# A change to a kernel

A Trainium2 kernel in Tile for eight cores. Each change is traced through the code before it is run; then its result is given, and at the end why.

## The inputs

From the reference program:

~~~python
kernel_name = 'mk_recurrent_d1_jaxref_r8_0c49fc'
~~~

The reference program's inputs, by name, type and shape, before any split over the cores:

~~~text
L0_attn_x: bfloat16 [2, 512, 512]
L0_attn_wq_a: bfloat16 [192, 512]
L0_attn_q_norm_w: bfloat16 [192]
L0_attn_wq_b: bfloat16 [6144, 192]
L0_attn_wkv_a: bfloat16 [128, 512]
L0_attn_kv_norm_w: bfloat16 [64]
L0_attn_wkv_b: bfloat16 [8192, 64]
L0_attn_wo: bfloat16 [512, 4096]
L0_ffn_W_base: bfloat16 [512, 512]
L0_ffn_b_base: bfloat16 [512]
L0_ffn_W_router: bfloat16 [8, 512]
L0_ffn_lora_A: bfloat16 [8, 16, 512]
L0_ffn_lora_B: bfloat16 [8, 512, 16]
~~~

## The kernel

This version passes the check below. Parts that the changes do not touch are left out, as marked.

~~~python
import random
import ml_dtypes
import numpy as np
from concourse import bass, mybir
from concourse.libnrt import (TRN2_NUM_CORES_PER_NODE, PhysicalAddress, get_dma_mask_from_physical,
                              logical_to_physical_core_id)
BF = mybir.dt.bfloat16
F32 = mybir.dt.float32
ALU = mybir.AluOpType
ACTF = mybir.ActivationFunctionType
AX = mybir.AxisListType
NEG = -1.0e30
SCALE = float(192.0 ** -0.5)
def input_shard_spec():
    g = ("core_b", "hbm")
    h = ("core_b", "hbm", "core_a")
    return {
        "L0_attn_x": ("core_a", g, None),
        "L0_attn_wq_b": (h, None),
        "L0_attn_wkv_b": (h, None),
        "L0_attn_wo": (None, h),
    }
def xfer(mask, dpa, sem, src, dst):
    return bass.RemoteDMATransfer(dma_engine_mask=mask, srcs=[src],
                                  dsts=[bass.Dst(dst, rid=dpa.rid, pnc=dpa.pnc, write_sem=sem)])
def consts():
    bf = ml_dtypes.bfloat16
    freqs = (1.0 / 10000.0 ** (np.arange(0, 64, 2, dtype=np.float32) / 64)).astype(np.float32)
    ang = np.outer(np.arange(512, dtype=np.float32), freqs).astype(np.float32)
    cos, sin = np.cos(ang), np.sin(ang)
    cosT = np.tile(np.repeat(cos.T, 2, 0), (2, 1))
    sinT = np.tile(np.stack([-sin.T, sin.T], 1).reshape(64, 512), (2, 1))
    rope_k = np.concatenate([np.repeat(cos, 2, 1), -sin, sin], 1).reshape(512, 128).astype(bf)
    return np.concatenate([cosT, sinT], 1).astype(bf), rope_k
class Plan:
    HOP = {"PE": 0.20, "ACT": 0.16, "DVE": 0.16, "POOL": 0.12, "X": 0.0, "OUT": 0.0}
    GATED = ("PE", "ACT", "DVE")
    def __init__(self, free, slots):
        self.free, self.slots, self.tasks = dict(free), dict(slots), []
    def buf(self, tag):
        return {"tag": tag, "users": [], "tile": None, "held": False}
    def add(self, engines, rank, deps, fn, bufs=(), lag=0.0, hold=0.0, gate=False):
        t = {"eng": list(engines.items()), "rank": rank, "deps": [d for d in deps if d is not None], "fn": fn, "bufs": bufs, "lag": lag, "hold": hold,
             "n": len(self.tasks), "gate": gate, "end": None, "by": None}
        for b in bufs:
            b["users"].append(t)
        self.tasks.append(t)
        return t
    def at(self, time):
        return {"end": time, "by": "X", "lag": 0.0, "n": None}
    def prepare(self):
        tasks = self.tasks
        self.deps = [[d["n"] for d in t["deps"] if d["n"] is not None] for t in tasks]
        self.base = [max([d["end"] for d in t["deps"] if d["n"] is None], default=0.0) for t in tasks]
# ... lines 55 to 58 left out
        bufs = []
# ... lines 60 to 63 left out
        self.bufs = bufs
        index = {id(b): k for k, b in enumerate(bufs)}
        self.tb = [[index[id(b)] for b in t["bufs"]] for t in tasks]
# ... lines 67 to 159 left out
def kernel(tc, ins, outs):
    nc = tc.nc
    NODE = TRN2_NUM_CORES_PER_NODE
    POOL = mybir.EngineType.Pool
# ... lines 164 to 166 left out
    wo, W_base, b_base = ins["L0_attn_wo"], ins["L0_ffn_W_base"], ins["L0_ffn_b_base"]
    W_router, lora_A, lora_B = ins["L0_ffn_W_router"], ins["L0_ffn_lora_A"], ins["L0_ffn_lora_B"]
# ... lines 169 to 172 left out
    with tc.sbuf_pool(name="sb", bufs=1) as sb, tc.sbuf_pool(name="wk", bufs=3) as wk, \
            tc.psum_pool(name="ps", bufs=2) as ps:
        T = lambda shape, dt, name: sb.tile(shape, dt, name=name)
        xs = T([128, 512], BF, "xs")
        wqa = T([96, 2, 512], BF, "wqa")
        wkva = T([128, 512], BF, "wkva")
        wla = T([128, 512], BF, "wla")
        wr = T([8, 512], BF, "wr")
        ropek = T([128, 128], BF, "ropek")
        kvw = T([128, 64], BF, "kvw")
        qnw_b = T([96, 2], BF, "qnw_b")
        mask = T([128, 128], BF, "mask")
        wkvs = T([128, 4, 2, 64], BF, "wkvs")
        wnope = T([128, 4, 192], BF, "wnope")
        wpe = T([128, 2, 192], BF, "wpe")
        rope = T([128, 1024], BF, "rope")
        won = T([128, 4, 512], BF, "won")
        wb = T([128, 4, 512], BF, "wb")
        lb = T([128, 4, 8, 16], BF, "lb")
        bB = T([128, 512], BF, "bB")
        nc.sync.dma_start(out=xs[:], in_=x[:, :])
        nc.sync.dma_start(out=wqa[:], in_=wq_a[:, :].rearrange("(k p) d -> p k d", p=96))
        nc.sync.dma_start(out=wkva[:], in_=wkv_a[:, :])
        pid = nc.sync.partition_id()
        tokblk = nc.sync.snap((pid % 4) * 128)
        nc.sync.dma_start(out=ropek[:], in_=ropek_d[bass.ds(tokblk, 128), :])
        nc.sync.dma_start(out=kvw[:], in_=kv_norm_w[:].partition_broadcast(128))
        nc.sync.dma_start(out=wla[:], in_=lora_A[:, :, :].rearrange("e r d -> (e r) d"))
        nc.sync.dma_start(out=wr[:], in_=W_router[:, :])
        nc.sync.dma_start(out=wkvs[:], in_=wkv_b[:, :].rearrange("(h d) c -> d h c", d=128).rearrange("d (h two) c -> d h two c", two=2))
        wqv = wq_b[:, :].rearrange("(h d) r -> d h r", d=192)
        nc.sync.dma_start(out=wnope[:], in_=wqv[0:128])
        nc.sync.dma_start(out=qnw_b[:], in_=q_norm_w[:].rearrange("(k p) -> p k", p=96))
        wqp = wq_b[:, :].rearrange("(p two d) r -> two d p r", two=2, d=192)
        nc.sync.dma_start(out=wpe[0:64], in_=wqp[0, 128:192])
        nc.sync.dma_start(out=wpe[64:128], in_=wqp[1, 128:192])
        nc.sync.dma_start(out=rope[:], in_=rope_d[:, :])
        def late_loads():
            nc.vector.memset(won[0:1, 0, 0:1], 0.0)
            nc.sync.dma_start(out=won[:], in_=wo[:, :].rearrange("(n p) v -> p n v", p=128))
        def ffn_loads():
            nc.scalar.copy(wb[0:1, 0, 0:1], ones[0:1, 0:1])
            nc.scalar.copy(lb[0:1, :, 0, 0:1], ones[0:1, 0:4].unsqueeze(2))
            nc.scalar.copy(bB[0:1, 0:1], ones[0:1, 0:1])
            nc.sync.dma_start(out=wb[:], in_=W_base[:, :].rearrange("(n p) d -> p n d", p=128))
            for n in range(4):
                nc.sync.dma_start(out=lb[:, n], in_=lora_B[:, n * 128:(n + 1) * 128, :].rearrange("e o r -> o e r"))
            nc.sync.dma_start(out=bB[:], in_=b_base[:].partition_broadcast(128))
        cosT, sinT = rope[:, 0:512], rope[:, 512:1024]
        wkn = lambda h: wkvs[:, h, 0, :]
        wv = lambda h: wkvs[:, h, 1, :]
        ones = T([128, 128], BF, "ones")
        ident = T([128, 128], BF, "ident")
        mhalf = T([128, 2], F32, "mhalf")
        tri = T([128, 128], BF, "tri")
        QTs = T([96, 2, 128], BF, "QTs")
# ... lines 229 to 231 left out
        nc.vector.memset(KCs[:, 192:194], 1.0)
        with tc.manual_schedule(engines={POOL}):
            nc.gpsimd.memset(ones[:], 1.0)
            nc.gpsimd.affine_select(ident[:], ones[:], pattern=[[-1, 128]], base=0, channel_multiplier=1,
                                    compare_op=ALU.is_equal, fill=0.0)
            nc.gpsimd.memset(mhalf[:], -0.5)
            nc.gpsimd.affine_select(tri[:], ones[:], pattern=[[1, 128]], base=0, channel_multiplier=-1,
                                    compare_op=ALU.is_ge, fill=0.0)
        QTa = T([96, 4, 2, 128], BF, "QTa")
        KCa = T([128, 4, 194], BF, "KCa")
        gxr = T([128, 4, 2, 128], BF, "gxr")
        W1b = T([96, 2, 2, 256], BF, "W1b")
        wvob = T([128, 2, 512], BF, "wvob")
        rec = [T([128, 4, 128], BF, f"rec{i}") for i in range(4)]
        fin = [T([128, 2, 512], BF, f"fin{i}") for i in range(4)]
        with tc.manual_schedule(engines={POOL}):
            nc.gpsimd.memset(mask[:], 0.0)
            nc.gpsimd.affine_select(mask[:], mask[:], pattern=[[-1, 128]], base=0, channel_multiplier=1,
                                    compare_op=ALU.is_ge, fill=NEG)
        def F(shape, dt):
            return ps.tile(shape, dt, name="F", tag="F", bufs=1)
        def S():
            return ps.tile([128, 512], F32, name="S", tag="S", bufs=4)
        sems_n = 13
        cc_cm = tc.collective(replica_groups=[list(range(8))],
                              shared_outs=[QTa[:], KCa[:], gxr[:], W1b[:], wvob[:]] + [r[:] for r in rec] + [f[:] for f in fin], sems=sems_n)
        with cc_cm as cc:
            sQ, sK, sG = cc.sems[0:3]
            srec, sfin = cc.sems[3:7], cc.sems[7:11]
            sW, sV = cc.sems[11:13]
            def arms():
                for arm in tc.SwitchCoreId([POOL], n=512):
                    me = arm.logical % 8
                    base = arm.logical - me
                    phys = lambda r: logical_to_physical_core_id((base + r) % NODE, arm.node_id_4, trn_type="TRN2")
                    yield arm, me, phys
            def to_group(sem, src, dst):
                for arm, me, phys in arms():
                    cc.remote_dma_fused([xfer(0xF << (4 * d), PhysicalAddress.from_phys(phys(me - me % 4 + d)), sem.sem,
                                              src(d), dst(me % 4)) for d in range(4)])
            def to_partner(sem, src, dst):
                for arm, me, phys in arms():
                    mate = phys((me + 4) % 8)
                    full = get_dma_mask_from_physical(phys(me), mate)
                    bits = [k for k in range(16) if (full >> k) & 1][:8]
                    assert len(bits) == 8
                    cc.remote_dma_fused([xfer(sum(1 << k for k in bits), PhysicalAddress.from_phys(mate), sem.sem, src, dst)])
            st = T([128, 6], F32, "st")
            mv = T([128, 2], F32, "mv")
            nmean = T([128, 1], F32, "nmean")
            ve = T([128, 1], F32, "ve")
            eps = T([128, 1], F32, "eps")
            rstd = T([128, 1], F32, "rstd")
            xc = T([128, 512], BF, "xc")
            xT = T([128, 4, 128], BF, "xT")
            xcT = T([128, 4, 128], BF, "xcT")
            wc = [T([128, 320], BF, f"wc{k}") for k in range(4)]
            wcl = T([128, 4, 136], BF, "wcl")
            jq = T([128, 192], BF, "jq")
            ss = T([128, 2], F32, "ss")
            kt = T([128, 64], BF, "kt")
            t1 = T([128, 64], F32, "t1")
            t2 = T([128, 32, 2], F32, "t2")
            rr = T([128, 2], F32, "rr")
            qn = T([128, 192], BF, "qn")
# ... lines 297 to 300 left out
            def absorb_k():
                pa = S()
                for k in range(2):
                    for h in range(4):
                        nc.tensor.matmul(pa[0:96, k * 256 + h * 64:k * 256 + h * 64 + 64], lhsT=wnope[:, h, k * 96:(k + 1) * 96],
                                         rhs=wkn(h), start=True, stop=True)
                return pa
            def absorb_pe():
                pb = ps.tile([128, 2, 2, 128], F32, name="PT", tag="PT", bufs=1)
                for k in range(2):
                    for p in range(2):
                        nc.tensor.matmul(pb[0:96, k, p, :], lhsT=wpe[:, p, k * 96:(k + 1) * 96], rhs=ident[:], start=True, stop=True)
                return pb
            def put_k(pa):
                for k in range(2):
                    nc.vector.tensor_scalar(W1[:, k, :, 0:128], pa[0:96, k * 256:k * 256 + 256].rearrange("p (a b) -> p a b", a=2),
                                            qnw[:, k:k + 1], None, op0=ALU.mult)
            def put_pe(k, pb):
                nc.scalar.mul(W1[:, k, :, 128:256], pb[0:96, k], qnw[:, k:k + 1])
            with tc.manual_schedule(engines={mybir.EngineType.PE, mybir.EngineType.Activation, mybir.EngineType.DVE, POOL}):
                pw_ = ps.tile([128, 256], F32, name="O", tag="O", bufs=2)
# ... lines 322 to 326 left out
                nc.vector.tensor_scalar(ve[:], mv[:, 1:2], 1e-5, None, op0=ALU.add)
                nc.gpsimd.tensor_tensor(rstd[:], ve[:], mhalf[:, 0:1], op=ALU.pow)
                nc.vector.tensor_scalar(nmean[:], mv[:, 0:1], -1.0, None, op0=ALU.mult)
                nc.vector.tensor_scalar(eps[:], ve[:], 1e-6, None, op0=ALU.mult)
                def fill(n, cols=256):
                    for _ in range(n):
                        nc.tensor.matmul(pw_[:, 0:cols], lhsT=wrm[:, 0:128], rhs=wrm[:, 0:cols], start=True, stop=True)
                pts = [ps.tile([128, 320], BF, name="S", tag="S", bufs=4) for k in range(4)]
                for group in (rows[0:2], rows[2:3]):
                    for k in range(4):
                        for src, c0, n in group:
                            nc.tensor.transpose(pts[k][:, c0:c0 + n], src[:, k * 128:(k + 1) * 128], ident[0:n, 0:n])
                px = F([128, 4, 128], BF)
                for k in range(4):
                    nc.tensor.transpose(px[:, k, :], xc[:, k * 128:(k + 1) * 128], ident[:])
                for k in range(4):
                    if k % 2:
                        nc.scalar.copy(wc[k][:], pts[k][:])
                    else:
                        nc.vector.tensor_copy(wc[k][:], pts[k][:])
                nc.vector.tensor_copy(xcT[:], px[:])
                fill(2)
                pr, pv = S()[:, 0:192], S()[:, 0:128]
                for k in range(4):
                    nc.tensor.matmul(pr, lhsT=xcT[:, k, :], rhs=wc[k][:, 0:192], start=(k == 0), stop=(k == 3))
                for k in range(4):
                    nc.tensor.matmul(pv, lhsT=xcT[:, k, :], rhs=wc[k][:, 192:320], start=(k == 0), stop=(k == 3))
                ptl = ps.tile([128, 4, 136], BF, name="PT", tag="PT", bufs=1)
                for k in range(4):
                    nc.tensor.transpose(ptl[:, k, 0:128], wla[:, k * 128:(k + 1) * 128], ident[:])
                    nc.tensor.transpose(ptl[:, k, 128:136], wr[:, k * 128:(k + 1) * 128], ident[0:8, 0:8])
                fill(4)
                nc.scalar.activation(jq[:], pr, ACTF.Square, scale=float(192 ** -0.5), accum_out=ss[:, 0:1])
                nc.scalar.activation(jq[:, 0:64], pv[:, 0:64], ACTF.Square, scale=0.125, accum_out=ss[:, 1:2])
                for k in range(2):
                    nc.vector.tensor_scalar(rr[:, k:k + 1], ss[:, k:k + 1], eps[:], None, op0=ALU.add)
                    nc.gpsimd.tensor_tensor(rr[:, k:k + 1], rr[:, k:k + 1], mhalf[:, 0:1], op=ALU.pow)
                pe = pv[:, 64:128].rearrange("p (i two) -> p two i", two=2)
                nc.vector.scalar_tensor_tensor(t1[:], pv[:, 64:128], rstd[:], ropek[:, 0:64], op0=ALU.mult, op1=ALU.mult)
                nc.vector.scalar_tensor_tensor(t2[:, :, 0], pe[:, 1, :], rstd[:], ropek[:, 64:96], op0=ALU.mult, op1=ALU.mult)
                nc.vector.scalar_tensor_tensor(t2[:, :, 1], pe[:, 0, :], rstd[:], ropek[:, 96:128], op0=ALU.mult, op1=ALU.mult)
                nc.vector.tensor_scalar(qn[:], pr, rr[:, 0:1], None, op0=ALU.mult)
                nc.vector.scalar_tensor_tensor(KCs[:, 128:192], pv[:, 0:64], rr[:, 1:2], kvw[:], op0=ALU.mult, op1=ALU.mult)
# ... lines 370 to 401 left out
                PEC = 0.000513
                def ptile(b, shape, dt):
                    b["tile"] = ps.tile(shape, dt, name=b["tag"], tag=b["tag"], bufs={"S": 4, "PT": 1, "O": 2, "F": 1}[b["tag"]])
                    return b["tile"]
                def engine(e):
                    return {"DVE": nc.vector, "POOL": nc.gpsimd}[e]
                def copy(e, out, in_):
                    nc.scalar.copy(out, in_) if e == "ACT" else engine(e).tensor_copy(out, in_)
                xQ, xK = g.at(11.65), g.at(11.65)
                cc.wait_inc(sQ, 8, acquire=[QTa[:]])
                cc.wait_inc(sK, 8, acquire=[KCa[:]])
                t_k = g.add({"DVE": 0.78}, -100, [], lambda e: put_k(pa))
                g.add({"ACT": 0.6}, -97, [], lambda e: ffn_loads())
                t_w = g.add({"POOL": 1.0}, -98, [t_k],
                            lambda e: (to_partner(sW, W1[:].rearrange("p a b c -> p (a b c)"), W1b[:].rearrange("p a b c -> p (a b c)")),
                                       cc.wait_inc(sW, 8, acquire=[W1b[:]])), lag=1.8)
                wvo = T([128, 2, 512], BF, "wvo")
                wots = [T([128, 2, 512], BF, f"wot{p}") for p in range(2)]
                tv = []
                for p in range(2):
                    bt, bw = g.buf("PT"), g.buf("F")
                    def wo_t(e, p=p, bt=bt):
                        pt = ptile(bt, [128, 2, 512], BF)
                        for q in range(2):
                            for n in range(4):
                                h = 2 * p + q
                                nc.tensor.transpose(pt[:, q, n * 128:(n + 1) * 128], won[:, n, h * 128:(h + 1) * 128], ident[:])
                    def wo_m(e, p=p, bw=bw):
                        pw = ptile(bw, [128, 512], F32)
                        for q in range(2):
                            nc.tensor.matmul(pw[q * 64:(q + 1) * 64, :], lhsT=wv(2 * p + q), rhs=wots[p][:, q, :], start=True, stop=True)
                    a = g.add({"PE": 0.53}, 1.15 + p, [g.at(13.2)], wo_t, bufs=[bt])
                    b = g.add({"DVE": 0.6, "ACT": 0.904}, 1.16 + p, [a], lambda e, p=p, bt=bt: copy(e, wots[p][:], bt["tile"][:]), bufs=[bt])
                    c = g.add({"PE": 0.75}, 2.5 + p, [b], wo_m, bufs=[bw])
                    tv.append(g.add({"DVE": 0.6, "ACT": 0.478}, 2.6 + p, [c], lambda e, p=p, bw=bw: copy(e, wvo[:, p, :], bw["tile"][:]), bufs=[bw]))
                t_v = g.add({"POOL": 1.0}, 5, tv + [t_w],
                            lambda e: (to_partner(sV, wvo[:].rearrange("p a b -> p (a b)"), wvob[:].rearrange("p a b -> p (a b)")),
                                       cc.wait_inc(sV, 8, acquire=[wvob[:]])), lag=1.8)
                qT = [T([128, 2, 512], BF, f"qT{p}") for p in range(4)]
                q_ready = {}
                def query(p, rank, src):
                    parts = {}
                    for o in (1, 0):
                        b = g.buf("S")
                        def mm(e, o=o, b=b):
                            dst = ptile(b, [128, 512], F32)
                            for k in range(2):
                                nc.tensor.matmul(dst[:].rearrange("p (a b) -> p a b", a=4),
                                                 lhsT=(W1 if p < 2 else W1b)[:, k, p % 2, o * 128:(o + 1) * 128],
                                                 rhs=QTa[:, :, k, :], start=(k == 0), stop=(k == 1))
                        parts[o] = (g.add({"PE": 1024 * PEC}, rank + 0.01 * (o or 3), src, mm, bufs=[b]), b)
                    yb, ys, ty, tz = (T([128, 512], BF, f"{n}{p}") for n in ("yb", "ys", "ty", "tz"))
                    by = parts[1][1]
                    cy = g.add({"ACT": 0.478, "DVE": 0.6}, rank + 0.1, [parts[1][0]], lambda e: copy(e, yb[:], by["tile"][:]), bufs=[by])
                    sh = g.add({"DVE": 0.335}, rank + 0.1, [cy], lambda e: nc.vector.stream_shuffle(
                        ys[:].bitcast(mybir.dt.int32), yb[:].bitcast(mybir.dt.int32), [k ^ 1 for k in range(32)]))
                    ry = g.add({"DVE": 0.335}, rank + 0.11, [cy], lambda e: nc.vector.tensor_tensor(ty[:], yb[:], cosT, op=ALU.mult))
                    rz = g.add({"DVE": 0.335}, rank + 0.12, [sh], lambda e: nc.vector.tensor_tensor(tz[:], ys[:], sinT, op=ALU.mult))
                    bx = parts[0][1]
                    for q in range(2):
                        lo, hi = q * 64, q * 64 + 64
                        cx = g.add({"ACT": 0.478, "DVE": 0.6}, rank + 0.2 + 0.01 * q, [parts[0][0]],
                                   lambda e, q=q, lo=lo, hi=hi: copy(e, qT[p][0:64, q, :], bx["tile"][lo:hi, :]), bufs=[bx])
                        ad = g.add({"DVE": 0.335}, rank + 0.2 + 0.01 * q, [ry, rz],
                                   lambda e, q=q, lo=lo, hi=hi: engine(e).tensor_tensor(qT[p][64:128, q, :], ty[lo:hi, :], tz[lo:hi, :], op=ALU.add))
                        q_ready[2 * p + q] = [cx, ad]
                part = [T([128, 512], BF, f"part{i}") for i in range(4)]
                sec = T([128, 4, 128], BF, "sec")
                gx = T([128, 4, 2, 128], BF, "gx")
                pv_done, pos = {}, {}
                state = {"rank": 0.0}
                def unit(i, heads):
                    r = state["rank"]
                    state["rank"] += 1.0
                    nb, n = i + 1, len(heads)
                    nk = nb * 128
                    bs, bt = g.buf("S"), g.buf("PT")
                    nm = T([128, n], F32, f"nm{i}_{heads[0]}")
                    P = wk.tile([128, n, nk], BF, name="P", bufs=5)
                    PT = wk.tile([128, n, nb, 128], BF, name="PTs", bufs=4)
                    def f_s(e):
                        s = ptile(bs, [128, 512], F32)
                        for a, h in enumerate(heads):
                            o = a * nk
                            nc.tensor.matmul(s[:, o:o + nk].rearrange("p (a b) -> p a b", a=nb), lhsT=qT[h // 2][:, h % 2, i * 128:(i + 1) * 128],
                                             rhs=KCa[:, 0:nb, 0:128], start=True, stop=False)
                            nc.tensor.matmul(s[:, o + i * 128:o + nk], lhsT=ident[:], rhs=mask[:], start=False, stop=True)
                    def f_max(e):
                        nc.vector.tensor_reduce(nm[:], bs["tile"][:, 0:n * nk].rearrange("p (a b) -> p a b", a=n), axis=AX.X, op=ALU.max, negate=True)
                    def f_exp(e):
                        for a in range(n):
                            nc.scalar.activation(P[:, a, :], bs["tile"][:, a * nk:(a + 1) * nk], ACTF.Exp, bias=nm[:, a:a + 1], scale=1.0)
                    def f_t(e):
                        pt = ptile(bt, [128, n, nb, 128], BF)
                        for a in range(n):
                            for t in range(nb):
                                nc.tensor.transpose(pt[:, a, t, :], P[:, a, t * 128:(t + 1) * 128], ident[:])
                    def f_pv(e):
                        for a, h in enumerate(heads):
                            if pos[i, h // 4]["tile"] is None:
                                ptile(pos[i, h // 4], [128, 4, 65], F32)
                            O = pos[i, h // 4]["tile"]
                            for t in range(nb):
                                nc.tensor.matmul(O[:, h % 4, :], lhsT=PT[:, a, t, :], rhs=KCa[:, t, 128:193], start=(t == 0), stop=(t == i))
                    need = sum((q_ready[h] for h in heads), []) + [xK]
                    a1 = g.add({"PE": n * (nk + 128) * PEC}, r + 0.5, need, f_s, bufs=[bs])
                    a2 = g.add({"DVE": n * nk / 960 + 0.07}, r + 0.4, [a1], f_max, bufs=[bs])
                    a3 = g.add({"ACT": n * (nk * 0.000833 + 0.146)}, r + 0.3, [a2], f_exp, bufs=[bs])
                    a4 = g.add({"PE": n * nk * PEC}, r + 0.2, [a3], f_t, bufs=[bt])
                    a5 = g.add({"DVE": n * nk * 0.00052 + 0.07, "ACT": n * nk * 0.000833 + 0.055}, r + 0.1, [a4],
                               lambda e: copy(e, PT[:], bt["tile"][:]), bufs=[bt])
                    grp = heads[0] // 4
                    if (i, grp) not in pos:
                        pos[i, grp] = g.buf("O")
                    a6 = g.add({"PE": n * nb * 65 * PEC}, r, [a5], f_pv, bufs=[pos[i, grp]])
                    pv_done.setdefault((i, grp), []).append(a6)
                    return r
                def unit_t(i, heads):
# ... lines 520 to 523 left out
                    PT = wk.tile([128, nb, n, 128], BF, name=f"PX{n}", bufs=4)
# ... lines 525 to 529 left out
                        def f_s(e, ts=ts, bs=bs):
                            s = ptile(bs, [128, 512], F32)
                            for a, t in enumerate(ts):
                                for c in range(0, n, 2):
                                    o = (a * n + c) * 128
                                    dst = s[:, o:o + 256].rearrange("p (a b) -> p a b", a=2)
                                    nc.tensor.matmul(dst, lhsT=KCa[:, t, 0:128], rhs=qT[heads[c] // 2][:, :, i * 128:(i + 1) * 128],
                                                     start=True, stop=True)
                        def f_exp(e, ts=ts, bs=bs):
                            m = len(ts) * n * 128
                            nc.scalar.activation(PT[:, ts[0]:ts[-1] + 1].rearrange("p a b c -> p (a b c)"), bs["tile"][:, 0:m], ACTF.Exp)
# ... lines 541 to 543 left out
                    def f_cut(e):
                        if e == "DVE":
                            nc.vector.tensor_tensor(PT[:, i], PT[:, i], tri[:].unsqueeze(1).to_broadcast([128, n, 128]), op=ALU.mult)
                        else:
                            nc.gpsimd.affine_select(PT[:, i], PT[:, i], pattern=[[0, n], [1, 128]], base=0, channel_multiplier=-1,
                                                    compare_op=ALU.is_ge, fill=0.0)
                    done.append(g.add({"DVE": n * 128 * 0.00052 + 0.07, "POOL": n * 128 * 0.00186}, r + 0.2, [done[-1]], f_cut))
                    def f_pv(e):
                        for a, h in enumerate(heads):
                            if pos[i, h // 4]["tile"] is None:
                                ptile(pos[i, h // 4], [128, 4, 65], F32)
                            O = pos[i, h // 4]["tile"]
                            for t in range(nb):
                                nc.tensor.matmul(O[:, h % 4, :], lhsT=PT[:, t, a, :], rhs=KCa[:, t, 128:193], start=(t == 0), stop=(t == i))
# ... lines 558 to 563 left out
                RI = T([128, 4, 2, 4], F32, "RI")
# ... lines 565 to 577 left out
                    def test(e):
                        ri = RI[:, lo:lo + len(blocks)].rearrange("p a b c -> p (a b c)")
                        nc.vector.tensor_scalar(cl[:], ri, 1e-30, 1e30, op0=ALU.max, op1=ALU.min)
                        nc.vector.scalar_tensor_tensor(cl[:], cl[:], 1.0, ri, op0=ALU.mult, op1=ALU.is_equal, accum_out=goodb[:])
                    a = g.add({"DVE": 0.45}, r, sum((normed[i] for i in blocks), []), test)
                    a = g.add({"PE": 0.1}, r, [a], lambda e: nc.tensor.matmul(ptile(b, [128, 512], F32)[0:1, 0:1], lhsT=goodb[:], rhs=ones[:, 0:1],
                                                                          start=True, stop=True), bufs=[b])
                    a = g.add({"DVE": 0.1}, r, [a], lambda e: nc.vector.tensor_copy(flag[:], b["tile"][0:1, 0:1]), bufs=[b])
                    return g.add({"PE": 0.1}, r, [a] + [parted[i] for i in blocks] + [t_v], lambda e: fallback(blocks, flag), bufs=[bf_], hold=0.5, gate=True)
                def fallback(blocks, flag):
                    v = nc.values_load(flag[0:1, 0:1], engines=[mybir.EngineType.PE, mybir.EngineType.Activation, mybir.EngineType.DVE])
                    f = lambda shape, dt: ps.tile(shape, dt, name="F", tag="F", bufs=1)
# ... lines 590 to 617 left out
                def finish_block(i, r):
                    oT = T([128, 4, 128], BF, f"oT{i}")
                    es = []
                    for grp in range(2):
# ... lines 622 to 624 left out
                        def norm(e, bo=bo, ri=ri, on=on):
                            nc.vector.reciprocal(ri, bo["tile"][:, :, 64])
                            nc.vector.tensor_tensor(on[:], bo["tile"][:, :, 0:64], ri.unsqueeze(2).to_broadcast([128, 4, 64]), op=ALU.mult)
                        def tr(e, on=on, bf_=bf_):
                            po = ptile(bf_, [128, 2, 128], BF)
                            for a in range(2):
                                nc.tensor.transpose(po[:, a, :], on[:, 2 * a:2 * a + 2, :].rearrange("p a b -> p (a b)"), ident[:])
                        rr_ = r[grp] - 0.5
                        n1 = g.add({"DVE": 0.55}, rr_, pv_done[i, grp], norm, bufs=[bo])
                        normed.setdefault(i, []).append(n1)
                        n2 = g.add({"PE": 0.132}, rr_, [n1], tr, bufs=[bf_])
                        es.append(g.add({"ACT": 0.264, "DVE": 0.198}, rr_, [n2],
                                        lambda e, grp=grp, bf_=bf_: copy(e, oT[:, 2 * grp:2 * grp + 2, :], bf_["tile"][:]), bufs=[bf_]))
                    bp = g.buf("S")
                    def proj(e):
                        pp = ptile(bp, [128, 512], F32)
                        for a in range(4):
                            nc.tensor.matmul(pp[:], lhsT=oT[:, a, :], rhs=(wvo if a < 2 else wvob)[:, a % 2, :], start=(a == 0), stop=(a == 3))
                    p1 = g.add({"PE": 4 * 512 * PEC}, r[1], es + [t_v], proj, bufs=[bp])
                    p2 = g.add({"ACT": 0.478, "DVE": 0.6}, r[1], [p1], lambda e: copy(e, part[i][:], bp["tile"][:]), bufs=[bp])
                    parted[i] = p2
                    def send(e):
                        to_group(srec[i], lambda d: part[i][:, d * 128:(d + 1) * 128], lambda m: rec[i][:, m, :])
                        cc.wait_inc(srec[i], 16, acquire=[rec[i][:]])
                    return lambda dep: g.add({"POOL": 1.0}, r[1], [p2, dep], send, lag=1.2)
                def ffn(rt, r):
                    wbt = T([128, 4, 512], BF, "wbt")
                    lbt = T([128, 512], BF, "lbt")
                    late = g.at(18.0)
                    ev = []
                    for k in range(5):
                        b = g.buf("PT")
                        def tr(e, k=k, b=b):
                            pt = ptile(b, [128, 512], BF)
                            for n in range(4):
                                src = wb[:, n, k * 128:(k + 1) * 128] if k < 4 else lb[:, n].rearrange("o e r -> o (e r)")
                                nc.tensor.transpose(pt[:, n * 128:(n + 1) * 128], src, ident[:])
                        def evac(e, k=k, b=b):
                            if k < 4:
                                copy(e, wbt[:, k, :], b["tile"][:])
                            else:
                                nc.scalar.mul(lbt[:], b["tile"][:], 2.0)
                        a = g.add({"PE": 512 * PEC}, r + 0.1 * k, [late], tr, bufs=[b])
                        ev.append(g.add({"ACT": 0.478, "DVE": 0.335} if k < 4 else {"ACT": 0.478}, r + 0.1 * k, [a], evac, bufs=[b]))
                    bx, bl = g.buf("PT"), g.buf("PT")
                    lg = T([128, 8], F32, "lg")
                    cs8 = T([128, 8], F32, "cs8")
                    mx = T([128, 8], F32, "mx")
                    ng = T([128, 1], F32, "ng")
                    ex = T([128, 8], F32, "ex")
                    me = T([128, 8], F32, "me")
                    dn = T([128, 1], F32, "dn")
                    rd = T([128, 1], F32, "rd")
                    hw = T([128, 128], BF, "hw")
                    hwT = T([128, 128], BF, "hwT")
                    def xtr(e):
                        px = ptile(bx, [128, 4, 128], BF)
                        for k in range(4):
                            nc.tensor.transpose(px[:, k, :], xs[:, k * 128:(k + 1) * 128], ident[:])
                    def logits(e):
                        pl = ptile(bl, [128, 2, 8], F32)
                        for k in range(4):
                            nc.tensor.matmul(pl[:, 0, :], lhsT=ones[:], rhs=wcl[:, k, 128:136], start=(k == 0), stop=(k == 3))
                        for k in range(4):
                            nc.tensor.matmul(pl[:, 1, :], lhsT=xT[:, k, :], rhs=wcl[:, k, 128:136], start=(k == 0), stop=(k == 3))
                    def top(e):
                        pl = bl["tile"]
                        nc.vector.tensor_copy(cs8[:], pl[:, 0, :])
                        nc.vector.scalar_tensor_tensor(lg[:], cs8[:], nmean[:], pl[:, 1, :], op0=ALU.mult, op1=ALU.add)
                        nc.vector.max(mx[:], lg[:])
                        nc.vector.tensor_scalar(ng[:], mx[:, 0:1], rstd[:], -1.0, op0=ALU.mult, op1=ALU.mult)
                    def gate(e):
                        nc.vector.scalar_tensor_tensor(me[:], lg[:], mx[:, 1:2], ex[:], op0=ALU.is_ge, op1=ALU.mult, accum_out=dn[:])
                        nc.vector.reciprocal(rd[:], dn[:])
                        nc.vector.scalar_tensor_tensor(hw[:].rearrange("p (e r) -> p e r", e=8), lh[:].rearrange("p (e r) -> p e r", e=8), rd[:],
                                                       me[:].unsqueeze(2).to_broadcast([128, 8, 16]), op0=ALU.mult, op1=ALU.mult)
                    a = g.add({"PE": 0.27}, rt, [], xtr, bufs=[bx])
                    a = g.add({"ACT": 0.478, "DVE": 0.335}, rt, [a], lambda e: copy(e, xT[:], bx["tile"][:]), bufs=[bx])
                    a = g.add({"PE": 0.3}, rt, [a], logits, bufs=[bl])
                    a = g.add({"DVE": 0.6}, rt, [a], top, bufs=[bl])
                    a = g.add({"ACT": 0.29}, rt, [a], lambda e: nc.scalar.activation(ex[:], lg[:], ACTF.Exp, bias=ng[:], scale=rstd[:]))
                    a = g.add({"DVE": 0.7}, rt, [a], gate)
                    bh = g.buf("PT")
                    a = g.add({"PE": 0.07}, rt, [a], lambda e: nc.tensor.transpose(ptile(bh, [128, 128], BF)[:], hw[:], ident[:]), bufs=[bh])
                    hwt = g.add({"ACT": 0.16, "DVE": 0.132}, rt, [a], lambda e: copy(e, hwT[:], bh["tile"][:]), bufs=[bh])
                    bg = g.buf("PT")
                    z = T([128, 512], F32, "z")
                    th = T([128, 512], F32, "th")
                    def base(e):
                        pg = ptile(bg, [128, 512], F32)
                        for k in range(4):
                            nc.tensor.matmul(pg[:], lhsT=xcT[:, k, :], rhs=wbt[:, k, :], start=(k == 0), stop=False)
                        nc.tensor.matmul(pg[:], lhsT=hwT[:], rhs=lbt[:], start=False, stop=True)
                    def out_g(e):
                        nc.vector.scalar_tensor_tensor(gx[:, :, 0, :], th[:].rearrange("p (d c) -> p d c", d=4), 1.0,
                                                       z[:].rearrange("p (d c) -> p d c", d=4), op0=ALU.add, op1=ALU.mult)
                    a = g.add({"PE": 5 * 512 * PEC}, r + 1, ev + [hwt], base, bufs=[bg])
                    a = g.add({"DVE": 0.6}, r + 1, [a], lambda e: nc.vector.scalar_tensor_tensor(z[:], bg["tile"][:], rstd[:], bB[:], op0=ALU.mult, op1=ALU.add), bufs=[bg])
                    a = g.add({"ACT": 0.52}, r + 1, [a], lambda e: nc.scalar.activation(th[:], z[:], ACTF.Tanh, scale=0.5))
                    a = g.add({"DVE": 0.6}, r + 1, [a], out_g)
                    c = g.add({"POOL": 0.55}, r, [], lambda e: nc.gpsimd.tensor_copy(gx[:, :, 1, :], xs[:].rearrange("p (d c) -> p d c", d=4)))
                    def send(e):
                        to_group(sG, lambda d: gx[:, d].rearrange("p a b -> p (a b)"), lambda m: gxr[:, m].rearrange("p a b -> p (a b)"))
                        cc.wait_inc(sG, 16, acquire=[gxr[:]])
                    return g.add({"POOL": 1.0}, r + 1, [a, c], send, lag=1.2)
                def to_rank0(blocks, sem, last):
                    for arm, me, phys in arms():
                        full = get_dma_mask_from_physical(phys(me), phys(0))
                        w = 2 if len(blocks) > 1 else 4
                        bits = [k for k in range(16) if (full >> k) & 1][-w * len(blocks):]
                        cc.remote_dma_fused([xfer(sum(1 << k for k in bits[w * n:w * n + w]), PhysicalAddress.from_phys(phys(0)),
                                                  sem.sem, sec[:, i, :], fin[i][:, me // 4, me % 4 * 128:me % 4 * 128 + 128])
                                             for n, i in enumerate(blocks)])
                        if me == 0 and last:
                            for n, done in enumerate(groups):
                                cc.wait_inc(sfin[n], 32 if len(done) == 1 else 16 * len(done), acquire=[fin[i][:] for i in done])
                def combine(i, r, deps):
                    tb = T([128, 128], F32, f"tb{i}")
                    b = g.buf("S")
                    def total(e):
                        t = ptile(b, [128, 512], F32)
                        for m in range(4):
                            nc.tensor.matmul(t[:, 0:128], lhsT=ident[:], rhs=rec[i][:, m, :], start=(m == 0), stop=(m == 3))
                    def f(e):
                        nc.vector.scalar_tensor_tensor(tb[:], b["tile"][:, 0:128], 0.5, gxr[:, i, 0, :], op0=ALU.mult, op1=ALU.mult)
                        nc.vector.tensor_tensor(sec[:, i, :], tb[:], gxr[:, i, 1, :], op=ALU.add)
                    a = g.add({"PE": 512 * PEC}, r, deps, total, bufs=[b])
                    return g.add({"DVE": 0.54}, r, [a], f)
                query(0, 0.0, [t_k, xQ])
                query(1, 1.0, [t_k, xQ])
                rs = []
                for p in range(4):
                    if p in (1, 2):
                        query(1 + p, state["rank"] + 0.9, [t_w])
                    rs.append(unit_t(3, [2 * p, 2 * p + 1]))
                t_g = ffn(1.12, rs[1] + 0.95)
                send3 = finish_block(3, [rs[1] + 1, rs[3] + 1])
# ... lines 762 to 790 left out
~~~

## The check

Each version is built for the chip and then run in the instruction-level simulator with its race detector on. The run must end, and the outputs must be finite and agree with the reference within bounds. A version can fail by a data race, a semaphore race, a deadlock, NaN or inf, wrong values, a read of memory that it has not written, or a refusal by the build. The simulator fills memory that was never written with NaN and refuses most reads of bytes that still belong to an earlier tile. Tile gives a tile its slot at its first write; tiles of one tag take their slots in the order in which the code first writes them, while other ready work may be reordered; a deadlock over slots is found when the kernel is built.

## Change 1, to the kernel above

~~~diff
--- before.py
+++ after.py
@@ -19,6 +19,9 @@
         "L0_attn_wq_b": (h, None),
         "L0_attn_wkv_b": (h, None),
         "L0_attn_wo": (None, h),
+        "L0_ffn_W_base": (g, None),
+        "L0_ffn_b_base": (g,),
+        "L0_ffn_lora_B": (None, g, None),
     }
 def xfer(mask, dpa, sem, src, dst):
     return bass.RemoteDMATransfer(dma_engine_mask=mask, srcs=[src],
@@ -187,9 +190,9 @@
         wpe = T([128, 2, 192], BF, "wpe")
         rope = T([128, 1024], BF, "rope")
         won = T([128, 4, 512], BF, "won")
-        wb = T([128, 4, 512], BF, "wb")
-        lb = T([128, 4, 8, 16], BF, "lb")
-        bB = T([128, 512], BF, "bB")
+        wb = T([128, 512], BF, "wb")
+        lb = T([128, 8, 16], BF, "lb")
+        bB = T([128, 128], BF, "bB")
         nc.sync.dma_start(out=xs[:], in_=x[:, :])
         nc.sync.dma_start(out=wqa[:], in_=wq_a[:, :].rearrange("(k p) d -> p k d", p=96))
         nc.sync.dma_start(out=wkva[:], in_=wkv_a[:, :])
@@ -211,12 +214,11 @@
             nc.vector.memset(won[0:1, 0, 0:1], 0.0)
             nc.sync.dma_start(out=won[:], in_=wo[:, :].rearrange("(n p) v -> p n v", p=128))
         def ffn_loads():
-            nc.scalar.copy(wb[0:1, 0, 0:1], ones[0:1, 0:1])
-            nc.scalar.copy(lb[0:1, :, 0, 0:1], ones[0:1, 0:4].unsqueeze(2))
+            nc.scalar.copy(wb[0:1, 0:1], ones[0:1, 0:1])
+            nc.scalar.copy(lb[0:1, 0, 0:1], ones[0:1, 0:1])
             nc.scalar.copy(bB[0:1, 0:1], ones[0:1, 0:1])
-            nc.sync.dma_start(out=wb[:], in_=W_base[:, :].rearrange("(n p) d -> p n d", p=128))
-            for n in range(4):
-                nc.sync.dma_start(out=lb[:, n], in_=lora_B[:, n * 128:(n + 1) * 128, :].rearrange("e o r -> o e r"))
+            nc.sync.dma_start(out=wb[:], in_=W_base[:, :])
+            nc.sync.dma_start(out=lb[:], in_=lora_B[:, :, :].rearrange("e o r -> o e r"))
             nc.sync.dma_start(out=bB[:], in_=b_base[:].partition_broadcast(128))
         cosT, sinT = rope[:, 0:512], rope[:, 512:1024]
         wkn = lambda h: wkvs[:, h, 0, :]
@@ -239,7 +241,8 @@
                                     compare_op=ALU.is_ge, fill=0.0)
         QTa = T([96, 4, 2, 128], BF, "QTa")
         KCa = T([128, 4, 194], BF, "KCa")
-        gxr = T([128, 4, 2, 128], BF, "gxr")
+        xhr = T([128, 4, 321], mybir.dt.int32, "xhr")
+        xres = T([128, 4, 128], BF, "xres")
         W1b = T([96, 2, 2, 256], BF, "W1b")
         wvob = T([128, 2, 512], BF, "wvob")
         rec = [T([128, 4, 128], BF, f"rec{i}") for i in range(4)]
@@ -254,7 +257,7 @@
             return ps.tile([128, 512], F32, name="S", tag="S", bufs=4)
         sems_n = 13
         cc_cm = tc.collective(replica_groups=[list(range(8))],
-                              shared_outs=[QTa[:], KCa[:], gxr[:], W1b[:], wvob[:]] + [r[:] for r in rec] + [f[:] for f in fin], sems=sems_n)
+                              shared_outs=[QTa[:], KCa[:], xhr[:], xres[:], W1b[:], wvob[:]] + [r[:] for r in rec] + [f[:] for f in fin], sems=sems_n)
         with cc_cm as cc:
             sQ, sK, sG = cc.sems[0:3]
             srec, sfin = cc.sems[3:7], cc.sems[7:11]
@@ -284,7 +287,9 @@
             rstd = T([128, 1], F32, "rstd")
             xc = T([128, 512], BF, "xc")
             xT = T([128, 4, 128], BF, "xT")
-            xcT = T([128, 4, 128], BF, "xcT")
+            xh = T([128, 321], mybir.dt.int32, "xh")
+            xcT = xh[:, 0:256].bitcast(BF).rearrange("p (k t) -> p k t", k=4)
+            hwT = xh[:, 256:320].bitcast(BF)
             wc = [T([128, 320], BF, f"wc{k}") for k in range(4)]
             wcl = T([128, 4, 136], BF, "wcl")
             jq = T([128, 192], BF, "jq")
@@ -344,7 +349,7 @@
                         nc.scalar.copy(wc[k][:], pts[k][:])
                     else:
                         nc.vector.tensor_copy(wc[k][:], pts[k][:])
-                nc.vector.tensor_copy(xcT[:], px[:])
+                nc.vector.tensor_copy(xcT, px[:])
                 fill(2)
                 pr, pv = S()[:, 0:192], S()[:, 0:128]
                 for k in range(4):
@@ -467,7 +472,7 @@
                         q_ready[2 * p + q] = [cx, ad]
                 part = [T([128, 512], BF, f"part{i}") for i in range(4)]
                 sec = T([128, 4, 128], BF, "sec")
-                gx = T([128, 4, 2, 128], BF, "gx")
+                gl = T([128, 4, 128], BF, "gl")
                 pv_done, pos = {}, {}
                 state = {"rank": 0.0}
                 def unit(i, heads):
@@ -648,24 +653,21 @@
                         cc.wait_inc(srec[i], 16, acquire=[rec[i][:]])
                     return lambda dep: g.add({"POOL": 1.0}, r[1], [p2, dep], send, lag=1.2)
                 def ffn(rt, r):
-                    wbt = T([128, 4, 512], BF, "wbt")
-                    lbt = T([128, 512], BF, "lbt")
-                    late = g.at(18.0)
-                    ev = []
-                    for k in range(5):
-                        b = g.buf("PT")
-                        def tr(e, k=k, b=b):
-                            pt = ptile(b, [128, 512], BF)
-                            for n in range(4):
-                                src = wb[:, n, k * 128:(k + 1) * 128] if k < 4 else lb[:, n].rearrange("o e r -> o (e r)")
-                                nc.tensor.transpose(pt[:, n * 128:(n + 1) * 128], src, ident[:])
-                        def evac(e, k=k, b=b):
-                            if k < 4:
-                                copy(e, wbt[:, k, :], b["tile"][:])
-                            else:
-                                nc.scalar.mul(lbt[:], b["tile"][:], 2.0)
-                        a = g.add({"PE": 512 * PEC}, r + 0.1 * k, [late], tr, bufs=[b])
-                        ev.append(g.add({"ACT": 0.478, "DVE": 0.335} if k < 4 else {"ACT": 0.478}, r + 0.1 * k, [a], evac, bufs=[b]))
+                    wbt = T([128, 4, 128], BF, "wbt")
+                    lbt = T([128, 128], BF, "lbt")
+                    bt = g.buf("PT")
+                    def wtr(e):
+                        pt = ptile(bt, [128, 5, 128], BF)
+                        for k in range(5):
+                            nc.tensor.transpose(pt[:, k, :], wb[:, k * 128:(k + 1) * 128] if k < 4 else lb[:].rearrange("o e r -> o (e r)"), ident[:])
+                    def lev(e):
+                        if e == "ACT":
+                            nc.scalar.mul(lbt[:], bt["tile"][:, 4, :], 2.0)
+                        else:
+                            nc.vector.tensor_scalar(lbt[:], bt["tile"][:, 4, :], 2.0, None, op0=ALU.mult)
+                    a = g.add({"PE": 640 * PEC}, r, [g.at(17.0)], wtr, bufs=[bt])
+                    ev = [g.add({"ACT": 0.478, "DVE": 0.335}, r, [a], lambda e: copy(e, wbt[:], bt["tile"][:, 0:4, :]), bufs=[bt]),
+                          g.add({"ACT": 0.16, "DVE": 0.132}, r + 0.01, [a], lev, bufs=[bt])]
                     bx, bl = g.buf("PT"), g.buf("PT")
                     lg = T([128, 8], F32, "lg")
                     cs8 = T([128, 8], F32, "cs8")
@@ -676,7 +678,6 @@
                     dn = T([128, 1], F32, "dn")
                     rd = T([128, 1], F32, "rd")
                     hw = T([128, 128], BF, "hw")
-                    hwT = T([128, 128], BF, "hwT")
                     def xtr(e):
                         px = ptile(bx, [128, 4, 128], BF)
                         for k in range(4):
@@ -706,27 +707,34 @@
                     a = g.add({"DVE": 0.7}, rt, [a], gate)
                     bh = g.buf("PT")
                     a = g.add({"PE": 0.07}, rt, [a], lambda e: nc.tensor.transpose(ptile(bh, [128, 128], BF)[:], hw[:], ident[:]), bufs=[bh])
-                    hwt = g.add({"ACT": 0.16, "DVE": 0.132}, rt, [a], lambda e: copy(e, hwT[:], bh["tile"][:]), bufs=[bh])
+                    hwt = g.add({"ACT": 0.16, "DVE": 0.132}, rt, [a], lambda e: copy(e, hwT, bh["tile"][:]), bufs=[bh])
+                    rs_ = g.add({"POOL": 0.1}, rt - 0.5, [], lambda e: nc.gpsimd.tensor_copy(xh[:, 320:321].bitcast(F32), rstd[:]))
+                    def send(e):
+                        for arm, me, phys in arms():
+                            trs = []
+                            for d in range(4):
+                                dpa = PhysicalAddress.from_phys(phys(me - me % 4 + d))
+                                trs.append(xfer(0x7 << (4 * d), dpa, sG.sem, xh[:], xhr[:, me % 4]))
+                                trs.append(xfer(0x8 << (4 * d), dpa, sG.sem, xs[:, d * 128:(d + 1) * 128], xres[:, me % 4]))
+                            cc.remote_dma_fused(trs)
+                        cc.wait_inc(sG, 16, acquire=[xhr[:], xres[:]])
+                    sent = g.add({"POOL": 1.0}, rt + 0.5, [hwt, rs_], send, lag=2.5)
                     bg = g.buf("PT")
-                    z = T([128, 512], F32, "z")
-                    th = T([128, 512], F32, "th")
+                    z = T([128, 4, 128], F32, "z")
+                    th = T([128, 4, 128], F32, "th")
                     def base(e):
-                        pg = ptile(bg, [128, 512], F32)
-                        for k in range(4):
-                            nc.tensor.matmul(pg[:], lhsT=xcT[:, k, :], rhs=wbt[:, k, :], start=(k == 0), stop=False)
-                        nc.tensor.matmul(pg[:], lhsT=hwT[:], rhs=lbt[:], start=False, stop=True)
-                    def out_g(e):
-                        nc.vector.scalar_tensor_tensor(gx[:, :, 0, :], th[:].rearrange("p (d c) -> p d c", d=4), 1.0,
-                                                       z[:].rearrange("p (d c) -> p d c", d=4), op0=ALU.add, op1=ALU.mult)
-                    a = g.add({"PE": 5 * 512 * PEC}, r + 1, ev + [hwt], base, bufs=[bg])
-                    a = g.add({"DVE": 0.6}, r + 1, [a], lambda e: nc.vector.scalar_tensor_tensor(z[:], bg["tile"][:], rstd[:], bB[:], op0=ALU.mult, op1=ALU.add), bufs=[bg])
+                        pg = ptile(bg, [128, 4, 128], F32)
+                        for i in range(4):
+                            for k in range(5):
+                                nc.tensor.matmul(pg[:, i, :], lhsT=xhr[:, i, k * 64:(k + 1) * 64].bitcast(BF), rhs=wbt[:, k, :] if k < 4 else lbt[:],
+                                                 start=(k == 0), stop=(k == 4))
+                    def f_z(e):
+                        for i in range(4):
+                            nc.vector.scalar_tensor_tensor(z[:, i, :], bg["tile"][:, i, :], xhr[:, i, 320:321].bitcast(F32), bB[:], op0=ALU.mult, op1=ALU.add)
+                    a = g.add({"PE": 5 * 512 * PEC}, r + 1, ev + [sent], base, bufs=[bg])
+                    a = g.add({"DVE": 0.8}, r + 1, [a], f_z, bufs=[bg])
                     a = g.add({"ACT": 0.52}, r + 1, [a], lambda e: nc.scalar.activation(th[:], z[:], ACTF.Tanh, scale=0.5))
-                    a = g.add({"DVE": 0.6}, r + 1, [a], out_g)
-                    c = g.add({"POOL": 0.55}, r, [], lambda e: nc.gpsimd.tensor_copy(gx[:, :, 1, :], xs[:].rearrange("p (d c) -> p d c", d=4)))
-                    def send(e):
-                        to_group(sG, lambda d: gx[:, d].rearrange("p a b -> p (a b)"), lambda m: gxr[:, m].rearrange("p a b -> p (a b)"))
-                        cc.wait_inc(sG, 16, acquire=[gxr[:]])
-                    return g.add({"POOL": 1.0}, r + 1, [a, c], send, lag=1.2)
+                    return g.add({"DVE": 0.6}, r + 1, [a], lambda e: nc.vector.scalar_tensor_tensor(gl[:], th[:], 1.0, z[:], op0=ALU.add, op1=ALU.mult))
                 def to_rank0(blocks, sem, last):
                     for arm, me, phys in arms():
                         full = get_dma_mask_from_physical(phys(me), phys(0))
@@ -746,8 +754,8 @@
                         for m in range(4):
                             nc.tensor.matmul(t[:, 0:128], lhsT=ident[:], rhs=rec[i][:, m, :], start=(m == 0), stop=(m == 3))
                     def f(e):
-                        nc.vector.scalar_tensor_tensor(tb[:], b["tile"][:, 0:128], 0.5, gxr[:, i, 0, :], op0=ALU.mult, op1=ALU.mult)
-                        nc.vector.tensor_tensor(sec[:, i, :], tb[:], gxr[:, i, 1, :], op=ALU.add)
+                        nc.vector.scalar_tensor_tensor(tb[:], b["tile"][:, 0:128], 0.5, gl[:, i, :], op0=ALU.mult, op1=ALU.mult)
+                        nc.vector.tensor_tensor(sec[:, i, :], tb[:], xres[:, i, :], op=ALU.add)
                     a = g.add({"PE": 512 * PEC}, r, deps, total, bufs=[b])
                     return g.add({"DVE": 0.54}, r, [a], f)
                 query(0, 0.0, [t_k, xQ])
~~~

### Trace

1. Hunks in order.
 - The shard spec gives `W_base` rows, `b_base` and `lora_B` axis 1 the split `g`.
 - `wb`, `lb` and `bB` shrink to a 128-output shard, and `ffn_loads` follows.
 - `gxr` becomes `xhr` [128,4,321] int32 plus `xres` [128,4,128] bf16; both enter `shared_outs`.
 - `xcT` and `hwT` become views of `xh` [128,321] int32.
 - `gx` becomes the local `gl`.
 - `ffn` uses one PT tile for five transposes, adds the POOL copy `rs_`, sends inputs instead of outputs on `sG`, and computes four token blocks locally.
 - `combine` reads `gl` and `xres`.

2. Is the shard the one the core needs? Before, `to_group` sent column block d to group member d, and `part[i][:, d * 128:(d + 1) * 128]` does likewise. A core therefore owns column block `me % 4`. `x` has its token axis split by the same `g`, and `tokblk` is `(pid % 4) * 128`, so shard `g` corresponds to `me % 4`. `W_base` becomes [128,512], `lora_B` [8,128,16] and `b_base` [128]. These match `wb`, `lb` through "e o r -> o e r", and `bB`.

3. Loads. The ACT writes touch `wb[0:1, 0:1]`, `lb[0:1, 0, 0:1]` and `bB[0:1, 0:1]`, each one element from `ones`. The three DMAs then cover all of each tile, and the tracked write-after-write orders them. The `lb` runs are 16 bf16 each, 8 per partition and 1024 in all, far from a descriptor limit.

4. The `xh` layout. Words 0:256 as bf16 are 512 elements, so "p (k t) -> p k t" gives [128,4,128]. Words 256:320 give [128,128], and word 320 holds one fp32. Writers are `nc.vector.tensor_copy(xcT, px[:])`, the `hwt` copy, and the POOL copy of `rstd` through a float view with no conversion. All 321 words have a writer before `send`: `sent` depends on `hwt` and `rs_`, while `xcT` was written in the earlier straight code. Starts are 0, 1024 and 1280 bytes, all aligned to their element sizes. POOL reads and writes SBUF only.

5. Could the remote DMA read `xh` or `xs` early? `rs_` and `send` are both issued from POOL, where issue order alone proves nothing about completion. The source operands `xh[:]` and `xs[:, d * 128:(d + 1) * 128]` are named in the transfers, however, so Tile's recorded accesses make the send wait for DVE, ACT, POOL and the `xs` load. The removed send also had a DVE writer and a POOL writer for one source. After the send no printed line writes `xh` or `xs`, so no write-after-read hazard remains.

6. Semaphore arithmetic on `sG`. For d=0 the masks are 0x007 and 0x008, for d=1 0x070 and 0x080, and for d=3 0x7000 and 0x8000; all sixteen bits are disjoint. A sender posts 3 + 1 = 4 at each destination, and four senders give 16, the value in `cc.wait_inc(sG, 16, ...)`. The per-engine count agrees with `to_partner` (8 bits, wait 8) and `to_rank0` (4 bits from eight cores, wait 32). Only the total 16 admits a read, and it needs every engine of both transfers. No other printed increment uses `sG`, so a different set of increments cannot meet the wait.

7. Is three engines legal for 128 partitions? Other printed masks have 2, 4 or 8 bits, and three does not divide 128. The Trainium skill's DMA page describes an ordinary DMA choosing a k that divides the slowest dimensions, but does not say how an explicit remote mask is divided. The row has 321 words and 321 = 3 × 107, so the total also divides by three. Nothing printed refuses it, and nothing printed proves it; this is residual uncertainty. The fused list grows from four to eight transfers, also without a stated limit.

8. Destinations. Sender m writes `xhr[:, m]`, [128,321] words, and `xres[:, m]`, [128,128]. For m=0, 1 and 3 the word offsets in `xhr` are 0, 321 and 963, disjoint, the last ending at 1284. All slots are filled before the acquire releases readers, including the slot the core sends to itself. No local instruction writes these buffers, so remote arrivals collide with nothing.

9. Could POOL deadlock across cores? `sent` needs the router chain and `rs_`; none of those needs `sG`. Sends precede the wait within the same task, and each core traces the same task list. The ranks run through the left-out scheduler, which cannot be read here. No cycle appears in the printed dependencies: `sent` leads to `base`, `f_z`, tanh, `gl`, then `combine`.

10. PT has one slot. `wtr` takes [128,5,128] bf16 = 1280 bytes, within one 2 KiB bank. Its users are `wtr`, the copy and `lev`; the next PT tile follows the last of them. `bg` is taken in `base`, which runs after `ev`, so the slot is not held by its own prerequisite.

11. Could the copy on ACT and `lev` on DVE read that bank at once? The Trainium skill's PSUM page counts read against read as a collision. Tile serializes two engines touching one bank of the same tensor, which orders these two readers.

12. Transposes. k=0 maps `wb[:, 0:128]` to [d,o], k=3 maps 384:512, and k=4 maps `lb` to [(e r), o]. Counts are even and contiguous, so the paired 2-byte writes land in place. `lev` doubles on either engine: ACT with `mul`, DVE with `tensor_scalar`.

13. `base`. For i=0,k=0 lhsT is words 0:64 viewed as [128,128] bf16; for i=1,k=2 words 128:192; for i=3,k=4 words 256:320, which is `hwT` against `lbt`. Every operand is bf16 with contraction 128. `pg` is 4×128×4 = 2048 bytes, exactly one bank. Does `start` at i=1 damage i=0? It clears bits of the whole bank, but group i=0 ended at k=4 and is never accumulated again; the PSUM page says data survives the clear. The groups are sequential and column-disjoint.

14. `f_z` takes PSUM [128,128], the fp32 view of word 320, and `bB` [128,128]: one PSUM tensor input, and SBUF inputs starting at partition 0. Row t of block i gets sender i's `rstd`, the right token scale. Tanh at 0.5 and `(th + 1) * z`, then 0.5 in `combine`, keep the old formula. `gl` rounds to bf16 as `gx` did.

15. `combine` reads `gl[:, i, :]` and `xres[:, i, :]`: token block i, own columns, equal to the old `gxr[:, i, 0]` and `gxr[:, i, 1]`. `t_g` is now the DVE task rather than a send; its left-out consumers cannot be checked, but the data edges on `gl` and `xres` are tracked. Space falls overall, since `wb` and `wbt` alone release 6 KiB while `xhr` and `xres` add about 4 KiB.

16. No fault emerges from the printed lines. The riskiest new access is the PE read of `xhr` after the split transfers; `cc.wait_inc(sG, 16, acquire=[xhr[:], xres[:]])` closes it with an exact 4×(3+1) count. What remains open is a builder objection to a three-engine mask or an eight-entry fused send. The forecast is a pass.

Verdict before the run: it passes the check (chance of passing: 77 in 100).

### Result

The version passed the check.

## Why change 1 passed

A near version produced NaN or inf:

~~~text
concourse.bass_interp.WorkerFailure: Worker process crashed during simulation: 6 (exit code 1), 8 (exit code 1)
Worker 6 raised bass_rust.NonfiniteError: xh_183 has 1 nan elements, 0.0012169003115264797%
(The other workers' errors are in this exception's `raised`, and on stderr.)
~~~

From that version to this one:

~~~diff
--- before.py
+++ after.py
@@ -242,5 +242,5 @@
         QTa = T([96, 4, 2, 128], BF, "QTa")
         KCa = T([128, 4, 194], BF, "KCa")
-        xhr = T([128, 4, 642], BF, "xhr")
+        xhr = T([128, 4, 321], mybir.dt.int32, "xhr")
         xres = T([128, 4, 128], BF, "xres")
         W1b = T([96, 2, 2, 256], BF, "W1b")
@@ -288,7 +288,7 @@
             xc = T([128, 512], BF, "xc")
             xT = T([128, 4, 128], BF, "xT")
-            xh = T([128, 642], BF, "xh")
-            xcT = xh[:, 0:512].rearrange("p (k t) -> p k t", k=4)
-            hwT = xh[:, 512:640]
+            xh = T([128, 321], mybir.dt.int32, "xh")
+            xcT = xh[:, 0:256].bitcast(BF).rearrange("p (k t) -> p k t", k=4)
+            hwT = xh[:, 256:320].bitcast(BF)
             wc = [T([128, 320], BF, f"wc{k}") for k in range(4)]
             wcl = T([128, 4, 136], BF, "wcl")
@@ -709,5 +709,5 @@
                     a = g.add({"PE": 0.07}, rt, [a], lambda e: nc.tensor.transpose(ptile(bh, [128, 128], BF)[:], hw[:], ident[:]), bufs=[bh])
                     hwt = g.add({"ACT": 0.16, "DVE": 0.132}, rt, [a], lambda e: copy(e, hwT, bh["tile"][:]), bufs=[bh])
-                    rs_ = g.add({"POOL": 0.1}, rt - 0.5, [], lambda e: nc.gpsimd.tensor_copy(xh[:, 640:642].bitcast(F32), rstd[:]))
+                    rs_ = g.add({"POOL": 0.1}, rt - 0.5, [], lambda e: nc.gpsimd.tensor_copy(xh[:, 320:321].bitcast(F32), rstd[:]))
                     def send(e):
                         for arm, me, phys in arms():
@@ -727,9 +727,9 @@
                         for i in range(4):
                             for k in range(5):
-                                nc.tensor.matmul(pg[:, i, :], lhsT=xhr[:, i, k * 128:(k + 1) * 128], rhs=wbt[:, k, :] if k < 4 else lbt[:],
+                                nc.tensor.matmul(pg[:, i, :], lhsT=xhr[:, i, k * 64:(k + 1) * 64].bitcast(BF), rhs=wbt[:, k, :] if k < 4 else lbt[:],
                                                  start=(k == 0), stop=(k == 4))
                     def f_z(e):
                         for i in range(4):
-                            nc.vector.scalar_tensor_tensor(z[:, i, :], bg["tile"][:, i, :], xhr[:, i, 640:642].bitcast(F32), bB[:], op0=ALU.mult, op1=ALU.add)
+                            nc.vector.scalar_tensor_tensor(z[:, i, :], bg["tile"][:, i, :], xhr[:, i, 320:321].bitcast(F32), bB[:], op0=ALU.mult, op1=ALU.add)
                     a = g.add({"PE": 5 * 512 * PEC}, r + 1, ev + [sent], base, bufs=[bg])
                     a = g.add({"DVE": 0.8}, r + 1, [a], f_z, bufs=[bg])
~~~

The easiest place to break was the packing of fp32 `rstd` beside bf16 data in one buffer that is then sent whole. In the near version `xh = T([128, 642], BF, "xh")` held it in `xh[:, 640:642].bitcast(F32)`. Each fp32 value was then also two bf16 elements, and its low half is arbitrary mantissa bits, which form a bf16 NaN when bits 14 to 7 are all ones and bits 6 to 0 are not all zero.

The message names `xh_183` with 1 NaN element. Its percentage is 1/(128 × 642) = 1/82176, so the whole tile was examined as bf16. The instruction is not named; likely it was the send's read of `xh[:]`. The fault depends on data.

Here `xh = T([128, 321], mybir.dt.int32, "xh")` and the int32 `xhr` carry the same 1284 bytes per partition (1284 for each of four senders in `xhr`) as integers, which have no NaN pattern. In `xhr` only real values are read as floats: `xhr[:, i, k * 64:(k + 1) * 64].bitcast(BF)` for the matmuls and `xhr[:, i, 320:321].bitcast(F32)` in `f_z`.

The rule comes from the check and the message: a NaN on the way fails. It is a matter of the type in which the send reads `xh[:]`. A raw copy would likely carry the near version's bits intact on a chip; not run.

The trace in hindsight. The forecast was right, but the main risk was never asked about. Step 4 came nearest: it listed the layout and the float view of word 320, yet did not ask what type the send reads, so the int32 declaration's purpose went unseen. Steps 6, 8 and 13 soundly closed the count (4 × (3 + 1) = 16), the destinations and the bank.

Step 7 is false in "Other printed masks have 2, 4 or 8 bits": the same send also prints `0x8 << (4 * d)`, a mask of one bit. Step 9 is false in treating `cc.wait_inc` as a wait that "Sends precede": by default it executes nothing, and later accesses to `xhr` and `xres` wait.

The pass settles, for build and simulator only, the three-engine mask, the eight-transfer send, the left-out scheduler and the left-out consumers of `t_g`, doubted in steps 7, 9 and 15.

To carry over. When a change packs fp32 values into a buffer declared bf16 and sends it whole, check which type the send reads: the low half of an fp32 value can be a bf16 NaN, while an integer declaration with float views at the consumers avoids that check.
